# A change to a kernel

A Trainium2 kernel in raw Bass. Each change is traced through the code before it is run; then its result is given, and at the end why.

## The inputs

The reference program's inputs, by name, type and shape:

~~~text
L0_attn_x: float32 [16, 512, 128]
L0_attn_qkv_w: float32 [384, 128]
L0_attn_qkv_b: float32 [384]
L0_attn_proj_w: float32 [128, 128]
L0_attn_proj_b: float32 [128]
L0_ffn_router_w: float32 [160, 128]
L0_ffn_expert_bias: float32 [160]
L0_ffn_w_gate: float32 [160, 64, 128]
L0_ffn_w_down: float32 [160, 128, 64]
L0_ffn_w_gate_shared: float32 [64, 128]
L0_ffn_w_down_shared: float32 [128, 64]
L0_c: float32 [16, 128]
L0_wmod: float32 [128, 768]
~~~

## The kernel

This version passes the check below. Parts that the changes do not touch are left out, as marked.

~~~python
from contextlib import ExitStack
import concourse.bass as bass
import concourse.mybir as mybir
from concourse.alu_op_type import AluOpType as ALU
F32, BF16, I32, U32 = mybir.dt.float32, mybir.dt.bfloat16, mybir.dt.int32, mybir.dt.uint32
ACT = mybir.ActivationFunctionType
AX = mybir.AxisListType
P = 128
NB, S, D = 16, 512, 128
NT = S // P
H, HD = 16, 8
NE, TOPK, INTER = 160, 8, 64
GRP = 4
LATE = 14
SPAN = S * TOPK // P
NPAGE1 = NE + LATE * SPAN
NPAGE = 2 * NE + NB * SPAN
NGRP1, NGRP = NPAGE1 // GRP, NPAGE // GRP
PCOL1 = -(-LATE * SPAN // P)
PCOL = PCOL1 - (-(NB - LATE) * SPAN // P)
SLOTS = 8
MAXROW = 48
Q_RUNS = ((0, (0, 0, 0)), (3, (1, 1)), (5, (2,)))
K_RUNS = ((0, (0, 1, 2)), (3, (0, 1)), (5, (0,)))
EPS = 1e-5
SCALE = 1.0 / HD ** 0.5
NEG = -3.0e38
WROW = INTER + D
PACK = GRP * INTER + GRP * D // 2
TAKEN = float(2 ** 18)
TILES = 8
# ... lines 32 to 38 stand in the diff
    def done(self, ins, name):
        assert self.names[self.k % len(self.names)] == name, (name, self.names[self.k % len(self.names)])
        self.k += 1
        ins.then_inc(self.sem, 1)
    def wait(self, eng, name, n):
        wait(eng, self.sem, n * len(self.names) + self.names.index(name) + 1)
def wait(eng, sem, value):
    if value > 0:
        eng.wait_ge(sem, value)
def merge(*streams):
    timed = []
    for order, (steps, start, end, *lag) in enumerate(streams):
        share = (end - start) / len(steps)
        for k, step in enumerate(steps):
            for j, (name, f) in enumerate(step.items()):
                at = start + share * (k + 0.5 + j * (lag[0] if lag else 0.9) / max(len(step) - 1, 1))
                timed.append((at, order, k, j, {name: f}))
    return [t[-1] for t in sorted(timed, key=lambda t: t[:4])]
def run(eng_name, eng, steps):
    for step in steps:
        if eng_name in step:
            step[eng_name](eng)
def build(nc, x, wts, brow, wexp, wpack, wds, const, constb, restb, out):
    with ExitStack() as ctx:
        def sb(name, shape, dt=F32):
            return ctx.enter_context(nc.sbuf_tensor(name, shape, dt))
        def sem(name):
            return ctx.enter_context(nc.semaphore(name))
        qd = nc.dram_tensor("q_stacks", (NB, 2, 64, 8 * S), BF16, kind="Internal").ap()
        kd = nc.dram_tensor("k_stacks", (NB, 2, 64, 8 * S), BF16, kind="Internal").ap()
        pages = nc.dram_tensor("pages", (NPAGE * P, D), F32, kind="Internal").ap()
        results = nc.dram_tensor("results", (NPAGE * P, D), F32, kind="Internal").ap()
        eb_d = nc.dram_tensor("eb_parts", (1, 3 * NE), BF16, kind="Internal").ap()
        ends_d = nc.dram_tensor("page_ends", (1, NB * NE), F32, kind="Internal").ap()
        table_d = nc.dram_tensor("page_table", (PCOL * P,), I32, kind="Internal").ap()
        nw = wts.shape[1]
        w_all = sb("w_all", [P, nw])
        col = {}
        at = 0
        for name, width in (("wq", D), ("wqr", D), ("wk", D), ("wkr", D), ("wv", D), ("wp", D), ("rw", NE),
                            ("wmod", 6 * D), ("cT", NB), ("wgs", INTER), ("bq", 1), ("bqr", 1), ("bk", 1),
                            ("bkr", 1), ("bp", 1), ("bv", 1)):
            col[name] = w_all[:, at:at + width]
            at += width
        assert at == nw
        eb_row = sb("eb_row", [1, NE])
        eb_part = sb("eb_part", [3, NE], BF16)
        wds_sb = sb("wds_sb", [P, D])
        c_all = sb("c_all", [P, const.shape[1]])
        cosT, sinT = c_all[:, 0:S], c_all[:, S:2 * S]
        ident = c_all[:, 2 * S:2 * S + P]
        iota_e = c_all[:, 2 * S + P:2 * S + P + NE]
        page_no = c_all[:, 2 * S + P + NE:2 * S + P + NE + PCOL]
        cb_all = sb("cb_all", [P, 10 * P], BF16)
        identb, upper, onesb, pick_lo, pick_hi, late = (cb_all[:, i * P:(i + 1) * P] for i in range(6))
        mask_w = cb_all[:, 6 * P:10 * P]
        shelf = sb("shelf", [P, 10, S], BF16)
        part = {"q": shelf[:, 0:3, :], "k": shelf[:, 3:6, :]}
        masked, rest_rows = shelf[:, 6:8, :], shelf[:, 8:10, :]
        work = sb("work", [P, 6, S])
        ones_row = sb("ones_row", [1, P])
        zero_row = sb("zero_row", [1, NE])
        mhalf = sb("mhalf", [P, NT])
        silu_c = sb("silu_c", [P, NB])
        sig_c = sb("sig_c", [P, NB])
        mod = sb("mod", [P, 6, NB])
        gsign = sb("gsign", [P, 2, NB])
        gabs = sb("gabs", [P, 2, NB])
        gneg = sb("gneg", [P, 2, NB])
        ga_bp = sb("ga_bp", [P, NB])
        bpv = sb("bpv", [P, 1])
        xr = sb("xr", [P, NB * NT, D])
        vh = sb("vh", [P, NB, S])
        qm = sb("qm", [P, 2, 2, S], BF16)
        km = sb("km", [P, 2, 2, S], BF16)
        qe = sb("qe", [P, 2, 2, S], BF16)
        ke = sb("ke", [P, 2, 2, S], BF16)
        prob = sb("prob", [P, 20, S])
        v_ext = sb("v_ext", [P, NT, H, 32])
        stat = sb("stat", [P, NT, 6])
# ... lines 119 to 121 left out
        xn = work[:, 0, :].rearrange("p (t d) -> p t d", d=D)
# ... lines 123 to 129 left out
        onorm = sb("onorm", [P, NT, D])
# ... lines 131 to 136 left out
        xn2 = sb("xn2", [P, NT, D])
        h2T = sb("h2T", [P, S])
        h2 = sb("h2", [P, NT, D])
        logit = sb("logit", [P, NT, NE])
        free_rows = sb("free_rows", [P, GRP, D])
        logit_cut = on_att[:, :, :].rearrange("p a t -> p (a t)")[:, 0:NT * NE].rearrange("p (t k) -> p t k", k=NE)
        chosen = sb("chosen", [P, NT, NE], BF16)
        v8 = sb("v8", [P, NT, TOPK])
        i8 = sb("i8", [P, NT, TOPK], U32)
        j8 = sb("j8", [P, NT, TOPK], U32)
        hit = sb("hit", [P, NT, TOPK, TOPK])
        pos8 = sb("pos8", [P, NT, TOPK])
        sg = sb("sg", [P, NT, TOPK])
        sg_sum = sb("sg_sum", [P, NT])
        pos_s = sb("pos_s", [P, NT * TOPK], U32)
        pos_all = sb("pos_all", [P, NB, NT * TOPK], U32)
        wts_all = sb("wts_all", [P, NB, NT * TOPK])
        step_p = sb("step_p", [P, 2, NE])
        place = xn2[:, :, :].rearrange("p t d -> p (t d)")[:, 0:2 * NE].rearrange("p (t k) -> p t k", k=NE)
        junk = on_att[:, :, :].rearrange("p a t -> p (a t)").bitcast(BF16)[:, 0:TOPK * NE] \
            .rearrange("p (k e) -> p k e", k=TOPK)
# ... lines 158 to 168 left out
        s_w, s_const, s_x, s_zero, s_set, s_zfill, s_rest = (
            sem(n) for n in ("s_w", "s_const", "s_x", "s_zero", "s_set", "s_zfill", "s_rest"))
        s_modd, s_modp, s_moda = sem("s_modd"), sem("s_modp"), sem("s_moda")
        s_eb, s_ebd = sem("s_eb"), sem("s_ebd")
        pre_d = Events(sem("pre_d"), ["stats", "aggr", "var", "xn", "q_a", "q_b", "q", "k_a", "k_b", "k"])
        pre_g = Events(sem("pre_g"), ["rstd", "q_rest", "q_3", "k_rest", "k_3"])
        pre_a = Events(sem("pre_a"), ["hT", "q_1", "q_2", "k_1", "v", "k_2"])
        pre_p = Events(sem("pre_p"), ["T", "q_a", "q_b", "k_a", "k_b", "v"])
        s_store = {"q": sem("s_store_q"), "k": sem("s_store_k")}
        s_mxp, s_mxd = sem("s_mxp"), sem("s_mxd")
        fin_d = Events(sem("fin_d"), ["m1", "rest", "m2", "m3"])
        s_finp, s_fina, s_mstore = sem("s_finp"), sem("s_fina"), sem("s_mstore")
        s_ldm = [sem(f"s_ldm{c}") for c in range(4)]
        s_lde = [sem(f"s_lde{c}") for c in range(4)]
        s_exp, s_exa = sem("s_exp"), sem("s_exa")
        s_pv, s_ov, s_ot, s_rd, s_on, s_vx = (sem(n) for n in ("s_pv", "s_ov", "s_ot", "s_rd", "s_on", "s_vx"))
        post_p = Events(sem("post_p"), ["onT", "proj", "attT", "h2T", "log0", "log1", "cnt", "bc", "z0", "z1", "h2"])
        post_a = Events(sem("post_a"), ["onT", "att", "h2T", "h2T_keep", "log0", "log1", "sig", "bc", "h2"])
        post_d = Events(sem("post_d"), ["x1", "stats", "aggr", "var", "xn", "v8", "i8", "cut", "chosen",
# ... lines 188 to 190 left out
                                        "pos_s", "pos_all", "wts", "same"])
        post_g = Events(sem("post_g"), ["rstd", "hit", "four", "two", "wts"])
        s_scat = sem("s_scat")
        s_ends = sem("s_ends")
        s_tab, s_tabd, s_pos = [sem("s_tab1"), sem("s_tab2")], [sem("s_tabd1"), sem("s_tabd2")], sem("s_pos")
        s_new = sem("s_new")
# ... lines 197 to 200 left out
        def plain_rows(e, n):
            for w, d in enumerate((qd, kd)):
                e.dma_start(d[bass.ds(n, 1), :, MAXROW:64].rearrange("o a r (g t) -> (r g) (o a) t", t=S),
                            rest_rows[:, w:w + 1, :].broadcast_to([P, 2, S])).then_inc(s_rest, 16)
        setup = [
            {"sp": lambda e: [
                e.dma_start(xr[:, 0:NT, :], x[0].rearrange("(t p) d -> p t d", p=P)).then_inc(s_x, 16),
                e.dma_start(w_all[:, :], wts).then_inc(s_w, 16),
# ... lines 209 to 230 left out
            {"act": lambda e: [e.wait_ge(s_w, 16),
                               e.activation(sig_c[:, :], col["cT"], ACT.Exp, scale=-1.0).then_inc(s_moda, 1)]},
            {"dve": lambda e: [e.wait_ge(s_moda, 1),
# ... lines 234 to 237 left out
                               e.tensor_tensor(silu_c[:, :], sig_c[:, :], col["cT"], ALU.mult).then_inc(s_modd, 1)]},
            {"pe": lambda e: [e.wait_ge(s_modd, 3),
                              [e.matmul(MB[:, j * NB:(j + 1) * NB], col["wmod"][:, j * D:(j + 1) * D], silu_c[:, :],
# ... lines 241 to 243 left out
            {"dve": lambda e: [
# ... lines 245 to 247 left out
                e.tensor_scalar(gsign[:, :, :], mod[:, 2::3, :], 0.0, 2.0, ALU.is_ge, ALU.mult).then_inc(s_modd, 1),
                e.tensor_scalar(gneg[:, :, :], mod[:, 2::3, :], -1.0, 0.25, ALU.mult, ALU.max).then_inc(s_modd, 1),
# ... lines 250 to 252 left out
                e.scalar_tensor_tensor(out=mod[:, 2::3, :], in0=gsign[:, :, :], scalar=-1.0, in1=gabs[:, :, :],
                                       op0=ALU.add, op1=ALU.mult).then_inc(s_modd, 1),
# ... lines 255 to 257 left out
                e.tensor_scalar(ga_bp[:, :], mod[:, 2, :], bpv[:, 0:1], None, ALU.mult).then_inc(s_modd, 1)]},
            {"dve": lambda e: [
                e.wait_ge(s_const, 80),
                e.tensor_scalar(rows[:, 0, 1, :], iota_e[0:1, :], float(P), float(P), ALU.mult, ALU.add).then_inc(s_set, 1),
# ... lines 262 to 275 left out
        def xtile(n, t):
            return xr[:, bass.ds(n * NT + t, 1), :].rearrange("p o d -> p (o d)")
        def seq(n):
            return xr[:, bass.ds(n * NT, NT), :]
        def mcol(j, n):
            return mod[:, j, bass.ds(n, 1)]
# ... lines 282 to 294 left out
        def clear(e, z):
            dst = pages[bass.ds(z * (ZG * GRP * P), ZG * GRP * P), :].rearrange("(b p r) c -> p b (r c)", b=ZG, p=P)
            src = free_rows[:, :, :].rearrange("p (o r) c -> p o (r c)", o=1).broadcast_to([P, ZG, GRP * D])
# ... lines 298 to 306 left out
        def pre(n):
            steps = []
            def ln(e):
                if n in X_DONE:
                    e.wait_ge(s_x, X_DONE[n])
                pre_p.wait(e, "T", n - 1)
# ... lines 313 to 327 left out
            def norm(e, half):
                if half == 0:
                    pre_g.wait(e, "rstd", n)
                    pre_p.wait(e, "T", n - 1)
                for t in (2 * half, 2 * half + 1):
                    last = e.tensor_scalar(xn[:, t, :], xtile(n, t), mv[:, t, 0:1], rstd[:, t:t + 1],
                                           ALU.subtract, ALU.mult)
                if half == 1:
                    pre_d.done(last, "xn")
            def tr(e):
# ... lines 338 to 345 left out
                pre_p.done(last, "T")
            def modulate(e):
                pre_p.wait(e, "T", n)
                if n == 0:
                    e.wait_ge(s_modd, MODDONE)
                pre_a.done(e.activation(hT[:, :], MA[:, :], ACT.Identity, bias=mcol(0, n), scale=mcol(1, n)), "hT")
# ... lines 352 to 354 left out
            for w, prev in (("q", None), ("k", "q")):
# ... lines 356 to 361 left out
                def rope_a(e, w=w):
# ... lines 363 to 365 left out
                    pre_d.done(e.scalar_tensor_tensor(out=rot_a[:, :], in0=MA[:, :], scalar=col["b" + w], in1=cosT,
                                                      op0=ALU.add, op1=ALU.mult), w + "_a")
# ... lines 368 to 370 left out
                def rope_b(e, w=w):
                    pre_p.wait(e, w + "_b", n)
                    pre_d.done(e.scalar_tensor_tensor(out=rot_b[:, :], in0=MA[:, :], scalar=col["b" + w + "r"],
                                                      in1=sinT, op0=ALU.add, op1=ALU.mult), w + "_b")
# ... lines 375 to 378 left out
                def part1(e, w=w):
                    pre_d.wait(e, w, n)
                    wait(e, s_store[w], 16 * 6 * n)
                    pre_a.done(e.activation(part[w][:, 0, :], full[:, :], ACT.Identity), w + "_1")
# ... lines 383 to 387 left out
                def part2(e, w=w):
                    pre_g.wait(e, w + "_rest", n)
                    pre_a.done(e.activation(part[w][:, 1, :], rest[:, :], ACT.Identity), w + "_2")
# ... lines 391 to 394 left out
                def store(e, w=w):
                    pre_g.wait(e, w + "_3", n)
                    stacks = (qd if w == "q" else kd)[bass.ds(n, 1)].rearrange("o a r (g t) -> (o a) r g t", t=S)
                    for first, parts in (Q_RUNS if w == "q" else K_RUNS):
                        m = len(parts)
                        for par in range(2):
                            dst = stacks[par, first * 8:(first + m) * 8].rearrange("(s r) g t -> (r g) s t", s=m)
                            src = part[w][par * 64:(par + 1) * 64, parts[0]:parts[0] + (1 if w == "q" else m), :]
                            e.dma_start(dst, src.broadcast_to([64, m, S]) if w == "q" and m > 1 else src) \
# ... lines 404 to 415 left out
            def v_keep(e):
                pre_p.wait(e, "v", n)
                pre_a.done(e.activation(vh[:, bass.ds(n, 1), :].rearrange("p o t -> p (o t)"), MA[:, :],
                                        ACT.Identity), "v")
# ... lines 420 to 439 left out
        def max_unit(n, g):
# ... lines 441 to 454 left out
            def reduce(e):
# ... lines 456 to 458 left out
                for h, i, c0 in pieces:
                    last = e.tensor_tensor_reduce(
                        out=masked[:, g % 2, c0:c0 + (i + 1) * P], in0=MX[g % 2][:, c0:c0 + (i + 1) * P],
                        in1=mask_w[:, S - (i + 1) * P:S], scale=1.0, scalar=NEG, op0=ALU.add, op1=ALU.max,
# ... lines 463 to 465 left out
        def max_end(n):
            def split(e):
# ... lines 468 to 470 left out
                fin_d.done(e.tensor_scalar(rmax_part[:, 0, :], flat, -1.0, None, ALU.mult), "m1")
                fin_d.wait(e, "m1", n)
                fin_d.done(e.scalar_tensor_tensor(out=rmax_rest[:, :], in0=flat, scalar=-1.0,
                                                  in1=rmax_part[:, 0, :], op0=ALU.mult, op1=ALU.subtract), "rest")
# ... lines 475 to 486 left out
            def keep(e):
                e.wait_ge(s_finp, n + 1)
                wait(e, s_mstore, 32 * n)
                e.activation(rmax_T[:, :], ma_b[0:64, 0:3 * P], ACT.Identity).then_inc(s_fina, 1)
            def store(e):
                wait(e, s_fina, n + 1)
                for par in range(2):
                    dst = qd[bass.ds(n, 1), par].rearrange("o r t -> (o r) t")[MAXROW:MAXROW + 3, :]
# ... lines 495 to 498 left out
        def stack(d, n, c):
            return d[bass.ds(n, 1)].rearrange("o a r t -> (o a r) t")[:, 2 * c * S:(2 * c + 2) * S]
# ... lines 501 to 511 left out
        def exp_unit(n, g):
# ... lines 513 to 525 left out
            def hide(e, pick, at):
# ... lines 527 to 531 left out
                if m == 2:
                    over = over.rearrange("p (m q) -> p m q", m=1).broadcast_to([P // 2, 2, P // 2])
# ... lines 534 to 541 left out
            def expo(e):
# ... lines 543 to 546 left out
                e.activation(prob[:, slot, :], ST[g % 3][:, :], ACT.Exp, scale=SCALE).then_inc(s_exa, 1)
# ... lines 548 to 558 left out
        def attend(q):
            n, c = divmod(q, 4)
            def vx(e):
# ... lines 562 to 565 left out
                e.activation(v_ext[:, :, 4 * c:4 * c + 4, 0:HD],
                             vh[:, bass.ds(n, 1), :].rearrange("p o (t h d) -> p (o t) h d", t=NT, d=HD)
                             [:, :, 4 * c:4 * c + 4, :], ACT.Identity).then_inc(s_vx, 1)
# ... lines 569 to 580 left out
            def take(e):
                e.wait_ge(s_pv, 4 * n + c + 1)
                wait(e, s_ot, 4 * n + c - 1)
                e.activation(oT[:, c % 2, :], PV[:, :], ACT.Identity).then_inc(s_ov, 1)
# ... lines 585 to 589 left out
            def norm(e):
# ... lines 591 to 597 left out
                e.tensor_tensor(onorm[:, :, 32 * c:32 * c + 32].rearrange("p t (g d) -> p t g d", g=4),
                                heads[:, :, :, 0:HD],
                                rden[:, :, :].rearrange("p t (g o) -> p t g o", o=1)
                                .broadcast_to([P, NT, 4, HD]), ALU.mult).then_inc(s_on, 1)
# ... lines 602 to 604 left out
        def core(i):
# ... lines 606 to 611 left out
            while todo_m or todo_e:
# ... lines 613 to 636 left out
        def scatter(e, n, t, k):
# ... lines 638 to 641 left out
            e.indirect_dma_start(
                out=pages, in_=h2[:, t, :], in_offset=None,
                out_offset=bass.IndirectOffsetOnAxis(ap=pos_s[:, t * TOPK + k:t * TOPK + k + 1], axis=0),
            ).then_inc(s_scat, 16)
        def ends_store(e, n):
            post_d.wait(e, "endp", n)
            e.dma_start(ends_d[:, bass.ds(n * NE, NE)], endp[:, n % 2, :]).then_inc(s_ends, 16)
        def over_rank(a):
            return a[:, :, :].rearrange("p t (k o) -> p t k o", o=1).broadcast_to([P, NT, TOPK, TOPK])
        def over_place(a):
            return a[:, :, :].rearrange("p t (o k) -> p t o k", o=1).broadcast_to([P, NT, TOPK, TOPK])
        def post(n):
            steps = []
            P_, A_, D_, G_ = post_p, post_a, post_d, post_g
# ... lines 656 to 661 left out
            def on_keep(e):
                P_.wait(e, "onT", n)
                D_.wait(e, "at1", n - 1)
                A_.done(e.activation(onT, MB[:, :], ACT.Identity), "onT")
# ... lines 666 to 669 left out
            def gate(e):
                P_.wait(e, "proj", n)
                A_.done(e.activation(att, MB[:, :], ACT.Identity, bias=ga_bp[:, bass.ds(n, 1)],
                                     scale=mcol(2, n)), "att")
            steps.append({"pe": proj, "act": gate})
# ... lines 675 to 679 left out
            def residual(e):
                P_.wait(e, "attT", n)
                D_.done(e.tensor_tensor(seq(n), seq(n), MB[:, :].rearrange("p (t d) -> p t d", d=D), ALU.add), "x1")
# ... lines 683 to 697 left out
            def norm(e, half):
                if half == 0:
                    G_.wait(e, "rstd", n)
                for t in (2 * half, 2 * half + 1):
                    last = e.tensor_scalar(xn2[:, t, :], xtile(n, t), mv2[:, t, 0:1], rstd2[:, t:t + 1],
                                           ALU.subtract, ALU.mult)
# ... lines 704 to 710 left out
            def modulate(e):
                P_.wait(e, "h2T", n)
                A_.done(e.activation(h2T[:, :], MB[:, :], ACT.Identity, bias=mcol(3, n), scale=mcol(4, n)), "h2T")
                wait(e, s_vx, 4 * (n + 1))
                A_.done(e.activation(vh[:, bass.ds(n, 1), :].rearrange("p o t -> p (o t)"), MB[:, :],
                                     ACT.Identity, bias=mcol(3, n), scale=mcol(4, n)), "h2T_keep")
            steps.append({"dve": lambda e: norm(e, 0)})
            steps += [{"dve": lambda e: norm(e, 1)}, {"pe": turn, "act": modulate}]
            for half in range(2):
# ... lines 720 to 729 left out
                def route_keep(e, half=half):
# ... lines 731 to 733 left out
                    A_.done(e.activation(logit[:, 2 * half:2 * half + 2, :],
                                         MB[:, 0:2 * NE].rearrange("p (t k) -> p t k", k=NE), ACT.Identity),
# ... lines 736 to 770 left out
            def sig(e):
                D_.wait(e, "v8", n)
                G_.wait(e, "hit", n - 1)
                A_.done(e.activation(sg[:, :, :], v8[:, :, :], ACT.Exp, scale=-1.0), "sig")
            def weigh(e):
                A_.wait(e, "sig", n)
                D_.done(e.tensor_scalar(sg[:, :, :], sg[:, :, :], 1.0, None, ALU.add), "w1")
                D_.wait(e, "w1", n)
                D_.done(e.reciprocal(sg[:, :, :], sg[:, :, :]), "w2")
                D_.wait(e, "w2", n)
                D_.done(e.tensor_reduce(sg_sum[:, :], sg[:, :, :], AX.X, ALU.add), "w3")
                D_.wait(e, "w3", n)
                D_.done(e.tensor_scalar(sg_sum[:, :], sg_sum[:, :], 1e-9, None, ALU.add), "w4")
                D_.wait(e, "w4", n)
                D_.done(e.reciprocal(sg_sum[:, :], sg_sum[:, :]), "w5")
            steps.append({"pe": count, "act": sig, "dve": weigh})
            now, then = n % 2, (n + 1) % 2
            paging = (
                ("total", lambda e: e.tensor_tensor(total[:, :], fill[:, :], MB[0:1, 0:NE], ALU.add)),
                ("newp_i", lambda e: e.tensor_scalar(newp_i[:, :], total[:, :], -0.5 - P / 2, 1.0 / P, ALU.add, ALU.mult)),
# ... lines 791 to 794 left out
                ("jump", lambda e: e.scalar_tensor_tensor(out=rows[:, now, 0, :], in0=curd[:, :], scalar=float(P),
                                                          in1=rows[:, now, 1, :], op0=ALU.mult, op1=ALU.subtract)),
                ("filled", lambda e: e.tensor_scalar(filled[:, :], fill[:, :], -float(P), None, ALU.add)),
                ("fill", lambda e: e.scalar_tensor_tensor(out=fill[:, :], in0=newp[:, :], scalar=-float(P),
                                                          in1=total[:, :], op0=ALU.mult, op1=ALU.add)),
                ("curd1", lambda e: e.scalar_tensor_tensor(out=curd[:, :], in0=endp[:, now, :], scalar=float(P),
                                                           in1=rows[:, now, 1, :], op0=ALU.mult, op1=ALU.subtract)),
                ("curd2", lambda e: e.scalar_tensor_tensor(out=curd[:, :], in0=newp[:, :], scalar=0.0, in1=curd[:, :],
                                                           op0=ALU.is_gt, op1=ALU.mult)),
                ("open", lambda e: e.tensor_tensor(rows[:, then, 1, :], rows[:, now, 1, :], curd[:, :], ALU.add)))
            def restart(e):
# ... lines 806 to 809 left out
                e.tensor_scalar(rows[:, now, 1, :], iota_e[0:1, :], float(P), float((NPAGE1 + 1) * P), ALU.mult, ALU.add) \
# ... lines 811 to 832 left out
            def spread_keep(e):
                P_.wait(e, "bc", n)
                D_.wait(e, "place1", n - 1)
                A_.done(e.activation(page_bc[:, :, :].rearrange("p a k -> p (a k)"), MB[:, 0:2 * NE],
                                     ACT.Identity), "bc")
# ... lines 838 to 841 left out
            for half in range(2):
# ... lines 843 to 854 left out
                def where(e, half=half):
                    z = MB[:, 0:2 * NE].rearrange("p (t k) -> p t k", k=NE)
                    wide = [page_bc[:, a:a + 1, :].broadcast_to([P, 2, NE]) for a in range(2)]
                    P_.wait(e, f"z{half}", n)
                    A_.wait(e, "bc", n)
                    D_.done(e.scalar_tensor_tensor(out=step_p[:, :, :], in0=z, scalar=TAKEN, in1=wide[0],
                                                   op0=ALU.is_ge, op1=ALU.mult), f"step{half}")
# ... lines 862 to 884 left out
            def back_keep(e):
                P_.wait(e, "h2", n)
                wait(e, s_scat, 16 * NT * TOPK * n)
                A_.done(e.activation(h2[:, :, :], MB[:, :].rearrange("p (t d) -> p t d", d=D), ACT.Identity), "h2")
            steps.append({"pe": back, "act": back_keep})
            def keep(e):
                D_.wait(e, "pos1", n)
                wait(e, s_scat, 16 * NT * TOPK * n)
                D_.done(e.tensor_scalar(pos_s[:, :], pos8[:, :, :].rearrange("p t k -> p (t k)"), -TAKEN, None, ALU.add), "pos_s")
                D_.done(e.tensor_scalar(pos_all[:, bass.ds(n, 1), :].rearrange("p o k -> p (o k)"),
                                        pos8[:, :, :].rearrange("p t k -> p (t k)"), -TAKEN, None, ALU.add), "pos_all")
                D_.done(e.scalar_tensor_tensor(out=sg[:, :, :], in0=sg[:, :, :], scalar=2.5,
                    in1=sg_sum[:, :].rearrange("p (t o) -> p t o", o=1).broadcast_to([P, NT, TOPK]),
                    op0=ALU.mult, op1=ALU.mult), "wts")
                G_.wait(e, "hit", n - 1)
                G_.wait(e, "wts", n - 1)
                D_.wait(e, "at1", n)
                D_.done(e.tensor_tensor(hit[:, :, :, :], over_rank(j8), over_place(i8), ALU.is_equal), "same")
            def same(e):
                D_.wait(e, "same", n)
                G_.done(e.tensor_tensor(hit[:, :, :, :], hit[:, :, :, :], over_place(sg), ALU.mult), "hit")
# ... lines 906 to 911 left out
                G_.done(e.tensor_tensor(wts_all[:, bass.ds(n, 1), :].rearrange("p o (k c) -> p (o k) c", c=1),
                                        flat[:, :, 0:1], flat[:, :, 1:2], ALU.add), "wts")
            steps.append({"dve": keep, "pool": same})
            return steps
        def scatters(n):
            return [{"pool": lambda e, t=t, k=k: scatter(e, n, t, k)} for t in range(NT) for k in range(TOPK)]
# ... lines 918 to 928 left out
        s_gbd, s_gbp, s_gba = (sem(n) for n in ("s_gbd", "s_gbp", "s_gba"))
        s_shu, s_sha, s_shw, s_shd, s_shx = (sem(n) for n in ("s_shu", "s_sha", "s_shw", "s_shd", "s_shx"))
        ones_sq = xn[:, 0, :]
        diag4 = hT[:, :].rearrange("p (a d) -> p a d", a=4)
        gb_half = [t[:, :, :, :].rearrange("p a h t -> p (a h t)").bitcast(F32).rearrange("p (n d) -> p n d", d=D)
# ... lines 934 to 936 left out
        def gate_step(q):
            def dg(e):
# ... lines 939 to 943 left out
                for a in range(4):
                    last = e.tensor_scalar(diag4[:, a, :], ident, mod[:, 5, 4 * q + a:4 * q + a + 1], None, ALU.mult)
# ... lines 946 to 953 left out
            def take(e):
# ... lines 955 to 958 left out
                e.activation(gb_half[half][:, at:at + 4, :].rearrange("p a d -> p (a d)"), MA[:, :],
                             ACT.Identity).then_inc(s_gba, 1)
            return {"dve": dg, "pe": mm, "act": take}
        hs = [rot_a, rot_b]
        wds_g = [full[:, 0:D], full[:, D:2 * D]]
        SH_UP, SH_DOWN = bank[5], [bank[6], bank[5]]
        def shared():
            up_steps, down_steps = [], []
            for m in range(NB // 2):
# ... lines 968 to 983 left out
                def scale(e, m=m, b=b):
# ... lines 985 to 988 left out
                    for half in range(2):
                        rows_ = slice(64 * half, 64 * half + 64)
                        last = e.tensor_tensor(wds_g[b][rows_, :], wds_sb[rows_, :], gb(2 * m + half)[rows_, :], ALU.mult)
                    last.then_inc(s_shw, 1)
                def down(e, m=m, b=b):
                    e.wait_ge(s_sha, m + 1)
                    e.wait_ge(s_shw, m + 1)
                    for t in range(NT):
                        for half in range(2):
                            rows_ = slice(64 * half, 64 * half + 64)
                            last = e.matmul(SH_DOWN[half][:, t * D:(t + 1) * D], hs[b][rows_, t * P:(t + 1) * P],
                                            wds_g[b][rows_, :], start=True, stop=True)
                    last.then_inc(s_shd, 1)
                def add(e, m=m, b=b):
                    e.wait_ge(s_shd, m + 1)
                    for half in range(2):
                        e.tensor_tensor(seq(2 * m + half), seq(2 * m + half),
                                        SH_DOWN[half][:, :].rearrange("p (t d) -> p t d", d=D), ALU.add) \
                         .then_inc(s_shx, 1)
                up_steps.append({"pe": up, "act": act, "dve": scale})
# ... lines 1009 to 1062 left out
        x_two = [arena[:, BASE[h] + HALFD * GRP * WROW:][:, 0:2 * GRP * D] for h in range(2)] \
# ... lines 1064 to 1068 left out
        y8 = vh[:, :, :].rearrange("p n t -> p (n t)").rearrange("p (i k d) -> p i k d", i=TILES, k=TOPK)
        o_sb = oT[:, :, :].rearrange("p a t -> p (a t)").rearrange("p (i d) -> p i d", d=D)
        s_wl = [sem(f"s_wl{g}") for g in range(DEEP)]
        s_xl = [sem(f"s_xl{m}") for m in range(SLOT)]
        s_ys = [sem(f"s_ys{r}") for r in range(2)]
        s_T, s_XD, s_XA, s_G, s_H, s_Y, s_YD, s_YA = (sem(n) for n in ("s_T", "s_XD", "s_XA", "s_G", "s_H", "s_Y", "s_YD", "s_YA"))
        LAST = NB - 1
        SETS = ((0, LATE, 0, PCOL1), (LATE, NB, PCOL1, PCOL))
        TABDONE = [2 * (last - first) + 2 for _, _, first, last in SETS]
        def table(k):
# ... lines 1079 to 1110 left out
            def expert(e):
                e.wait_ge(done, 2 * (c1 - c0))
                e.scalar_tensor_tensor(out=small[:, 2, c0:c1], in0=small[:, 1, c0:c1], scalar=-float(NE),
                                       in1=small[:, 0, c0:c1], op0=ALU.mult, op1=ALU.add).then_inc(done, 1)
                e.wait_ge(done, 2 * (c1 - c0) + 1)
                e.tensor_scalar(table_i[:, c0:c1], small[:, 2, c0:c1], float(P), float((NE - 1) * P), ALU.mult, ALU.min) \
# ... lines 1117 to 1129 left out
        NSTEP, FIRST, SPREAD = NGRP // 2, 15, 16
        def b_rows(d, m):
            return d[bass.ds(m * 2 * GRP * P, 2 * GRP * P), :].rearrange("(g p q) d -> p g (q d)", g=2, q=GRP)
# ... lines 1133 to 1139 left out
        def w_down(G, j):
            half = slice(64 * (j % 2), 64 * (j % 2) + 64)
            at = GRP * INTER + (j // 2) * D
            return w_in[G % DEEP][half, j, INTER:WROW] if entry(G) is not None else w_flat[G % DEEP][half, at:at + D]
        def weights_in(G):
            return 16 * sum(1 if entry(g) is None else GRP for g in range(G % DEEP, G + 1, DEEP))
        def b_load(e, k):
            at = entry(4 * k)
            if at is not None:
                _, wrow = nc.values_load_multi_w_load_instructions(
                    tab[0:1, bass.ds(at, 4 * GRP)], engines=[mybir.EngineType.SP],
                    min_val=0, max_val=(NE - 1) * P,
                    skip_runtime_bounds_check_because="every entry is a count, at least 0, and cut at the last expert")
            for g in range(4):
# ... lines 1154 to 1161 left out
                else:
                    for j in range(GRP):
                        e.dma_start(w_in[G % DEEP][:, j, :], wexp[bass.ds(wrow[g * GRP + j], P), :]) \
# ... lines 1165 to 1167 left out
        def rows_in(e, m):
            if m >= NSTEP:
# ... lines 1170 to 1173 left out
            if 2 * m == NGRP1:
                e.wait_ge(s_scat, 16 * NT * TOPK * NB)
            e.dma_start(x_two[m % SLOT].rearrange("p (g c) -> p g c", g=2), b_rows(pages, m)).then_inc(s_xl[m % SLOT], 16)
        def y_store(e, m):
            e.wait_ge(s_YD, m + 1)
            e.wait_ge(s_YA, m + 1)
            e.dma_start(b_rows(results, m), y_sb[:, m % 2, :, :].rearrange("p (g j) d -> p g (j d)", g=2)) \
             .then_inc(s_ys[m % 2], 16)
        def b_step(m):
            def tr(e):
                e.wait_ge(s_xl[m % SLOT], 16 * (m // SLOT + 1))
                if m == 0:
                    e.wait_ge(s_mxd, NB * 4 * UNITS)
                wait(e, s_XD, m)
                wait(e, s_XA, m)
                for two in range(2):
                    for q in range(GRP):
                        last = e.transpose(TX[two][:, :].rearrange("d (p q) -> d q p", q=GRP)[:, q, :],
                                           x_two[m % SLOT][:, (two * GRP + q) * D:(two * GRP + q + 1) * D], ident)
                last.then_inc(s_T, 1)
            def xt(e, two, s_mine):
                e.wait_ge(s_T, m + 1)
                wait(e, s_G, m - 1)
                if m == 1:
                    e.wait_ge(s_tabd[0], TABDONE[0])
                dst = x_T[m % 2][:, two * GRP * P:(two + 1) * GRP * P]
                if two == 0 and m < SWITCH:
                    e.tensor_copy(dst, TX[two][:, :]).then_inc(s_mine, 1)
                else:
                    wait(e, s_mine, m)
                    e.activation(dst, TX[two][:, :], ACT.Identity).then_inc(s_mine, 1)
            def gate(e, m=m - 1):
                e.wait_ge(s_XD, m + 1)
                e.wait_ge(s_XA, m + 1)
                wait(e, s_H, m)
                for two in range(2):
                    G = 2 * m + two
                    e.wait_ge(s_wl[G % DEEP], weights_in(G))
                    for j in range(GRP):
                        half, at = 64 * (j % 2), two * GRP // 2 + j // 2
                        last = e.matmul(GT[half:half + 64, at * P:(at + 1) * P], w_gate(G, j),
                                        x_T[m % 2][:, (two * GRP + j) * P:(two * GRP + j + 1) * P],
                                        start=True, stop=True)
                last.then_inc(s_G, 1)
            def silu(e, m=m - 1):
                e.wait_ge(s_G, m + 1)
                wait(e, s_Y, m)
                e.activation(h_g, GT[:, :], ACT.Silu).then_inc(s_H, 1)
            def down(e, m=m - 2):
                e.wait_ge(s_H, m + 1)
                wait(e, s_YD, m)
                wait(e, s_YA, m)
                for two in range(2):
                    for j in range(GRP):
                        half, at = 64 * (j % 2), two * GRP // 2 + j // 2
                        last = e.matmul(YP[j % 2][:, at * D:(at + 1) * D], h_g[half:half + 64, at * P:(at + 1) * P],
                                        w_down(2 * m + two, j), start=True, stop=True)
                last.then_inc(s_Y, 1)
            def y_out(e, par, s_mine, m=m - 2):
                e.wait_ge(s_Y, m + 1)
                wait(e, s_ys[m % 2], 16 * (m // 2))
                dst = y_sb[:, m % 2, par::2, :]
                src = YP[par][:, :].rearrange("p (j d) -> p j d", d=D)
                if par == 0 and m < SWITCH:
                    e.tensor_copy(dst, src).then_inc(s_mine, 1)
                else:
                    wait(e, s_mine, m)
                    e.activation(dst, src, ACT.Identity).then_inc(s_mine, 1)
            steps = []
            if m < NSTEP:
                even, odd = (lambda e: xt(e, 0, s_XD)), (lambda e: xt(e, 1, s_XA))
                steps.append({"pe": tr, "dve": even, "act": odd} if m < SWITCH else
                             {"pe": tr, "act": lambda e: [even(e), odd(e)]})
            if 0 <= m - 2 < NSTEP:
                even_y, odd_y = (lambda e: y_out(e, 0, s_YD)), (lambda e: y_out(e, 1, s_YA))
                steps.append({"pe": down, "dve": even_y, "act": odd_y} if m - 2 < SWITCH else
                             {"pe": down, "act": lambda e: [even_y(e), odd_y(e)]})
            if 0 <= m - 1 < NSTEP:
                steps.append({"pe": gate, "act": silu})
            if 0 <= m - 2 < NSTEP:
                steps.append({"act": lambda e: y_store(e, m - 2)})
# ... lines 1255 to 1261 stand in the diff
                e.wait_ge(s_pos, 5)
            for r in range(2):
                e.wait_ge(s_ys[r], 16 * ready)
            for t in range(NT):
                i, T = (n * NT + t) % TILES, n * NT + t
                if T < TILES:
                    e.wait_ge(s_shu, T + 1)
                sum_d.wait(e, "sum", T - TILES)
                for k in range(TOPK):
                    if k % 2 == 0:
                        e.wait_ge(s_Y, min(NGRP, NE // GRP + (T * TOPK + k) // 3) // 2)
                    e.indirect_dma_start(
# ... lines 1274 to 1285 stand in the diff
            sum_d.done(e.tensor_tensor(o_sb[:, i, :], o_sb[:, i, :], gb(n), ALU.mult), "gate")
            sum_d.wait(e, "gate", T)
            sum_d.done(e.tensor_tensor(o_sb[:, i, :], o_sb[:, i, :], xtile(n, t), ALU.add), "fin")
        def put(e, T):
            sum_d.wait(e, "fin", T)
            n, t, i = T // NT, T % NT, T % TILES
            e.dma_start(out[bass.ds(n, 1), t * P:(t + 1) * P, :].rearrange("o p d -> p (o d)"), o_sb[:, i, :]) \
             .then_inc(s_o[i], 16)
        def spread_rows(e):
            t = [buf.rearrange("p (n k) -> p n k", k=NT * TOPK).bitcast(I32)
                 for buf in (work[:, 0, :], work[:, 1, :], work[:, 2, :])]
            p_ = pos_all[:, :, :].bitcast(I32)
            e.wait_ge(s_gbp, 4)
            e.tensor_scalar(t[0], p_, 9, 9, ALU.logical_shift_right, ALU.logical_shift_left).then_inc(s_pos, 1)
            e.tensor_scalar(t[1], p_, 127, 2, ALU.bitwise_and, ALU.logical_shift_left).then_inc(s_pos, 1)
            e.tensor_scalar(t[2], p_, 7, 3, ALU.logical_shift_right, ALU.bitwise_and).then_inc(s_pos, 1)
            e.wait_ge(s_pos, 3)
# ... lines 1303 to 1308 stand in the diff
                    e.wait_ge(s_pv, 4 * NB - 1 + h)
                    if h == 0:
                        e.wait_ge(s_scat, 16 * NT * TOPK * LATE)
                    rows_in(e, h)
                    b_load(e, h)
                rows_in(e, 2)
                rows_in(e, 3)
                table_in(e, 0)
                stored = 0
                for k in range(2, NGRP // 4):
                    if k == 6:
                        run(name, e, table(1)[:1])
                    if k == NE // GRP // 4:
                        e.wait_ge(s_tab[0], 48)
                    if k == 20:
                        run(name, e, table(1)[1:])
# ... lines 1325 to 1331 stand in the diff
                    put(e, T)
                for i in range(TILES):
                    e.wait_ge(s_o[i], 16 * NB * NT // TILES)
            if name == "pool":
                for n in range(NB):
                    gathers(e, n)
            if name in ("pe", "dve", "act"):
                for m in range(FIRST, NSTEP + 2):
# ... lines 1340 to 1350 stand in the diff
        def beside(steps, first):
            def step(e, f, steps_done):
                wait(e, s_T, steps_done)
                f(e)
            return [{"pool": lambda e, f=st["pool"], g=(first + 13 * k // len(steps)) // 2: step(e, f, g)}
                    for k, st in enumerate(steps)]
        shared_at = {}
        for k, st in enumerate(shared()):
            shared_at.setdefault(SPREAD + 1 + 7 * k // 8, []).append(st)
        def tail():
            return merge((core(NB), 0.0, 0.15, 0.95), (post(NB - 2)[HALF:], 0.0, 0.22, 0.6), (scatters(NB - 3)[SHARE:], 0.0, 0.2),
                         (post(NB - 1), 0.25, 0.7, 0.6), (beside(scatters(NB - 2), 0), 0.24, 0.62),
                         (beside(scatters(NB - 1), 15), 0.71, 1.0),
                         ([st for m in range(FIRST) for st in b_step(m)], 0.13, 1.0, 0.0))
        def program(name):
            def f(e):
                norm, turned = ({k: f for k, f in pre(0)[2].items() if (k == "dve") == first} for first in (True, False))
                run(name, e, setup[:2] + pre(0)[:1] + setup[2:4] + [pre(0)[1], norm] + setup[4:6] + [turned] + setup[6:])
                for i in range(-2, NB):
                    run(name, e, turn_a(i))
                run(name, e, tail())
                experts(e, name)
            return f
        block = ctx.enter_context(nc.Block())
        block.sync(program("sp"))
        block.gpsimd(program("pool"))
        block.tensor(program("pe"))
        block.vector(program("dve"))
        block.scalar(program("act"))
def kernel(L0_attn_x, L0_attn_qkv_w, L0_attn_qkv_b, L0_attn_proj_w, L0_attn_proj_b, L0_ffn_router_w,
           L0_ffn_expert_bias, L0_ffn_w_gate, L0_ffn_w_down, L0_ffn_w_gate_shared, L0_ffn_w_down_shared,
           L0_c, L0_wmod):
    import ml_dtypes
    import numpy as np
    import concourse.bacc as bacc
    from concourse.bass_utils import run_bass_kernel_spmd
    a = lambda v: np.asarray(v)
    qkv_w, qkv_b = a(L0_attn_qkv_w), a(L0_attn_qkv_b)
    h2, par, d = np.arange(8), np.arange(2), np.arange(HD)
    order = ((2 * h2[None, None, :] + par[:, None, None]) * HD + d[None, :, None]).reshape(-1)
    turned = ((2 * h2[None, None, :] + par[:, None, None]) * HD + ((d + HD // 2) % HD)[None, :, None]).reshape(-1)
    wq, wk, wv = qkv_w[0:D], qkv_w[D:2 * D], qkv_w[2 * D:3 * D]
    bq, bk, bv = qkv_b[0:D], qkv_b[D:2 * D], qkv_b[2 * D:3 * D]
    wts = np.concatenate([
        wq[order].T, wq[turned].T, wk[order].T, wk[turned].T, wv.T, a(L0_attn_proj_w).T, a(L0_ffn_router_w).T,
        a(L0_wmod), a(L0_c).T, a(L0_ffn_w_gate_shared).T, bq[order][:, None], bq[turned][:, None],
        bk[order][:, None], bk[turned][:, None], a(L0_attn_proj_b)[:, None], bv[:, None]], axis=1)
    wg, wd = a(L0_ffn_w_gate).transpose(0, 2, 1), a(L0_ffn_w_down).transpose(0, 2, 1)
    wexp = np.concatenate([wg, np.concatenate([wd, wd], axis=1)], axis=2).reshape(NE * P, WROW)
    gates = wg.reshape(NE // GRP, GRP, P, INTER).transpose(0, 2, 1, 3).reshape(NE * P // GRP, GRP * INTER)
    downs = wd.reshape(NE // GRP, GRP // 2, P, D).transpose(0, 2, 1, 3).reshape(NE * P // GRP, GRP * D // 2)
    wpack = np.concatenate([gates, downs], axis=1)
    freqs = (1.0 / 10000.0 ** (np.arange(HD // 2, dtype=np.float32) / np.float32(HD // 2))).astype(np.float32)
    angle = np.arange(S, dtype=np.float32)[:, None] * freqs[None, :]
    dd = order % HD
    cos = np.cos(angle).astype(np.float32).T[dd % (HD // 2)]
    sin = np.sin(angle).astype(np.float32).T[dd % (HD // 2)] * np.where(dd < HD // 2, -1.0, 1.0)[:, None]
    column = np.arange(PCOL)
    page_no = np.where(column < PCOL1, NE + column * P, NPAGE1 + NE + (column - PCOL1) * P)[None, :] + np.arange(P)[:, None]
    const = np.concatenate([cos, sin, np.eye(P), np.tile(np.arange(NE), (P, 1)), page_no], axis=1).astype(np.float32)
    r, c = np.arange(P)[:, None], np.arange(P)[None, :]
    pick_lo = np.tile(np.eye(P // 2, P), (2, 1))
    late = np.where(np.arange(P // 2)[:, None] > np.arange(P)[None, :], -1e9, 0.0)
    cut = P // 2 + P * np.arange(NT)
    at = np.arange(S)
    q_rest, k_rest = np.zeros((64 - MAXROW, S)), np.ones((64 - MAXROW, S))
    q_rest[3:3 + NT] = np.where(at[None, :] < cut[:, None], -1e9, 0.0)
    k_rest[3:3 + NT] = at[None, :] >= cut[:, None]
    restb = np.concatenate([np.repeat(q_rest, 8, axis=0), np.repeat(k_rest, 8, axis=0)], axis=1).astype(ml_dtypes.bfloat16)
    constb = np.concatenate([np.eye(P), (r < c) + TAKEN * (r == c), np.ones((P, P)), pick_lo, np.roll(pick_lo, P // 2, axis=1), np.tile(late, (2, 1)),
                             np.zeros((P, S - P)),
                             np.where(c > r, -1e9, 0.0)], axis=1).astype(ml_dtypes.bfloat16)
    arrays = {"x": a(L0_attn_x), "wts": wts, "brow": a(L0_ffn_expert_bias)[None, :],
              "wexp": wexp, "wpack": wpack, "wds": np.concatenate([a(L0_ffn_w_down_shared).T] * 2, axis=0), "const": const, "constb": constb, "restb": restb}
    arrays = {k: np.ascontiguousarray(v) for k, v in arrays.items()}
    nc = bacc.Bacc("TRN2", target_bir_lowering=False, num_devices=1)
    ins = [nc.dram_tensor(k, v.shape, mybir.dt.from_np(v.dtype), kind="ExternalInput").ap()
           for k, v in arrays.items()]
    out = nc.dram_tensor("out", (NB, S, D), F32, kind="ExternalOutput").ap()
    build(nc, *ins, out)
    return run_bass_kernel_spmd(nc, [arrays], core_ids=[0]).results[0]["out"]
~~~

## The check

Each version is built for the chip and then run in the instruction-level simulator with its race detector on. The run must end, and the outputs must be finite and agree with the reference within bounds. A version can fail by a data race, a semaphore race, a deadlock, NaN or inf, wrong values, a read of memory that it has not written, or a refusal by the build. The simulator fills memory that was never written with NaN and refuses most reads of bytes that still belong to an earlier tile.

## Change 1, to the kernel above

~~~diff
--- before.py
+++ after.py
@@ -32,7 +32,7 @@
 DEEP = 10
 SLOT = 3
 SWITCH = 28
-PUTS = 64
+PUTS = 80
 class Events:
     def __init__(self, sem, names):
         self.sem, self.names, self.k = sem, names, 0
@@ -1255,7 +1255,8 @@
             return steps
         s_gt = [sem(f"s_gt{i}") for i in range(TILES)]
         s_o = [sem(f"s_o{i}") for i in range(TILES)]
-        sum_d = Events(sem("sum_d"), ["mul", "sum", "gate", "fin"])
+        s_weighed = sem("s_weighed")
+        sum_d = Events(sem("sum_d"), ["sum", "gate", "fin"])
         def gathers(e, n):
             ready = (NE // GRP if n < LATE else 2 * NE // GRP) // 4 + SPAN // GRP // 4 * (n + 1)
             if n == 0:
@@ -1274,12 +1275,18 @@
                         out=y8[:, i, k, :], out_offset=None, in_=results[0:ready * 4 * GRP * P, :],
                         in_offset=bass.IndirectOffsetOnAxis(ap=pos_all[:, n, t * TOPK + k:t * TOPK + k + 1], axis=0),
                     ).then_inc(s_gt[i], 16)
+        def weigh(e, T):
+            n, t, i = T // NT, T % NT, T % TILES
+            e.wait_ge(s_gt[i], 16 * TOPK * (T // TILES + 1))
+            if T == 0:
+                post_g.wait(e, "wts", LAST)
+            for k in range(TOPK):
+                last = e.activation(y8[:, i, k, :], y8[:, i, k, :], ACT.Identity,
+                                    scale=wts_all[:, n, t * TOPK + k:t * TOPK + k + 1])
+            last.then_inc(s_weighed, 1)
         def combine(e, T):
             n, t, i = T // NT, T % NT, T % TILES
-            weights = wts_all[:, bass.ds(n, 1), t * TOPK:(t + 1) * TOPK].rearrange("p o (k c) -> p (o k) c", c=1)
-            e.wait_ge(s_gt[i], 16 * TOPK * (T // TILES + 1))
-            sum_d.done(e.tensor_tensor(y8[:, i, :, :], y8[:, i, :, :], weights.broadcast_to([P, TOPK, D]), ALU.mult), "mul")
-            sum_d.wait(e, "mul", T)
+            e.wait_ge(s_weighed, T + 1)
             wait(e, s_o[i], 16 * (T // TILES))
             sum_d.done(e.tensor_reduce(o_sb[:, i, :], y8[:, i, :, :].rearrange("p k d -> p d k"), AX.X, ALU.add), "sum")
             sum_d.wait(e, "sum", T)
@@ -1303,6 +1310,8 @@
             e.tensor_tensor(t[0], t[0], t[1], ALU.add).then_inc(s_pos, 1)
             e.wait_ge(s_pos, 4)
             e.tensor_tensor(p_, t[0], t[2], ALU.add).then_inc(s_pos, 1)
+        def weigh_at(T):
+            return 30 + 7 * (T + 1) // 4
         def experts(e, name):
             if name == "sp":
                 for h in range(2):
@@ -1325,7 +1334,7 @@
                         table_in(e, 1)
                         e.wait_ge(s_tab[1], 48)
                     b_load(e, k)
-                    while PUTS + 13 * stored // 4 < 4 * (k + 1) and stored < NB * NT:
+                    while PUTS + 7 * stored // 2 < 4 * (k + 1) and stored < NB * NT:
                         put(e, stored)
                         stored += 1
                 for T in range(stored, NB * NT):
@@ -1340,11 +1349,19 @@
                     run(name, e, b_step(m))
                     if m in shared_at:
                         run(name, e, shared_at[m])
+                    if name == "act":
+                        for T in range(NB * NT):
+                            if weigh_at(T) == m:
+                                weigh(e, T)
                     if m == SPREAD and name == "dve":
                         post_g.wait(e, "wts", LAST)
                         spread_rows(e)
                     if m == SWITCH + 2:
                         run(name, e, table(1) if name == "dve" else [])
+            if name == "act":
+                for T in range(NB * NT):
+                    if weigh_at(T) >= NSTEP + 2:
+                        weigh(e, T)
             if name == "dve":
                 for T in range(NB * NT):
                     combine(e, T)
~~~

### Trace

1. The hunks, in order.
 - `PUTS` goes from 64 to 80.
 - New semaphore `s_weighed`; `sum_d` loses the name "mul" and keeps "sum", "gate", "fin".
 - New `weigh(e, T)`: eight ACT activations in place on `y8[:, i, k, :]`, scaled by columns of `wts_all`, then one increment. `combine` loses the `s_gt` wait, the multiply and its "mul" wait, and gains a wait for `s_weighed`.
 - New `weigh_at(T) = 30 + 7 * (T + 1) // 4`.
 - The SP put condition becomes `PUTS + 7 * stored // 2 < 4 * (k + 1)`.
 - ACT calls `weigh` inside the m loop and again after it.

2. Constants. SPAN = 512*8/128 = 32, NPAGE1 = 160+448 = 608, NPAGE = 832, NGRP = 208, NSTEP = 104. The loop runs m = 15 to 105. T runs 0 to 63, TILES = 8.

3. `sum_d` counting. `wait` computes n*3+index+1. "sum" of T=0 is 1, "gate" 2, "fin" 3; T=63 gives 190, 191, 192. `combine` issues the three in that order, so the assertion in `done` holds. `gathers` calls `sum_d.wait(e, "sum", T - TILES)`: T=7 gives -3+1 = -2 and is skipped, T=8 gives 1, the sum of T=0. Every user goes through names, and no printed line waits for "mul" any longer.

4. Operands of `weigh`. `y8[:, i, k, :]` is [128,128] F32 in SBUF; `wts_all[:, n, c:c+1]` is [128,1] F32 in SBUF. The Trainium skill's ScalarE page allows scale as a [128,1] pointer operand and computes func(scale*in+bias). The code already gives Identity a pointer scale (`scale=mcol(2, n)`). Column t*8+k matches the removed `t * TOPK:(t + 1) * TOPK` view, so the product is the same, in fp32. Identity is listed among the cheap functions and needs no special table beside Silu.

5. Who writes `wts_all` before ACT reads it? The Pool add marked "wts". At T=0 ACT waits `post_g.wait(e, "wts", LAST)`, which covers all sixteen n. `weigh` calls are issued in rising T, so the T=0 wait precedes all others. Closed.

6. Who writes `y8` before ACT reads it? Eight gathers per tile, each +16 on `s_gt[i]`. T=0 waits 128, T=8 waits 256, T=63 waits 128*8 = 1024, the full total. Could gathers for T+8 fill the count for T? They are issued only after "sum" of T, which follows `s_weighed >= T+1`, which follows `weigh(T)`. No mixed counts.

7. From ACT's write to DVE's read. The increment sits on the eighth activation; the skill's tensor page calls the ACT queue strict FIFO, and the PSUM page says engine-attached increments fire on completion. DVE waits for T+1 and only ACT increments, one per tile: T=0 gives 1, T=63 gives 64. The reduce is therefore ordered after all eight. The next overwrite by DMA waits for that sum, so the write-after-read is also closed. Each activation touches a distinct k, so no ACT instruction reads an ACT neighbour's output.

8. What went with the removed lines? The `s_gt` wait also ordered DVE after the gathers; it is now transitive through ACT. The "mul" wait joined a DVE write to a DVE read; that write is gone. The `s_o` wait before writing `o_sb` stays. The "sum" to "gate" to "fin" waits stay, so `gb(n)` and `xtile` reads still come after a DVE wait for a later DVE completion than the shared adds.

9. Does each tile get weighed exactly once? T=0: 31; T=1: 33; T=8: 30+63//4 = 45; T=42: 30+301//4 = 105; T=43: 30+77 = 107, at least 106. So T=0..42 fall in the loop and 43..63 after it. All values are distinct and rising, so order is kept.

10. Can `weigh(T)` on ACT wait for work that ACT issues later? The gather for n needs both `s_ys` at 16*ready. n=0: ready = 10+2 = 12, so stores m=0..23; store 23 is in `b_step(25)`, before 31. In general the last store comes at step 25+4n, against first weighing at 31+7n. T=42, n=10: ready 32, store 63, step 65, before 105. n=14 and 15 need stores 99 and 103 and are weighed after the loop. Closed.

11. The gather's `s_Y` wait. T=0, k=6: 21. T=42, k=6: (40+342//3)//2 = 77, which is `down` of m=76 in `b_step(78)`. PE's `down` needs `s_H` and the YD/YA counts from ACT's earlier steps only, and ACT is at 105. The margin starts near nine steps and grows.

12. Slot recycling, T=8 at m=45: gather 8 waits for sum 0, DVE `combine(0)` waits for `weigh(0)` at 31. DVE reaches `combine` after its last b_step work (m-2 < 28, so m=29) and `table(1)` at m=30. ACT has not met a DVE-dependent weigh by then, since T=0..7 need no sum. Does `table(1)` hang on SP? SP runs its part at k == 6 and at k == 20, before any put: `put(0)` needs 80 < 4(k+1), first true at k=20, after that block. No cycle.

13. Puts against loads. SP blocks in `put(T)` until `weigh(T)`. T=0: k=20, groups to 83 loaded, gates to m=41 supplied; weighing needs `b_step(31)`, with gate 30. T=10: 80+35 = 115 < 4(k+1) gives k=28, groups to 115, m to 57; weighing at 30+77//4 = 49. T=36: 206 < 208 at k=51, all loads issued; weighing at 94. T=37: 209, after the loop. Row loads inside `b_load` fall partly in lines left out; the printed prologue (rows 0..3 before k=2) and the weight supply leave about eight steps of margin.

14. The reverse wait: `combine(8)` needs `s_o[0] >= 16`, so `put(0)`. `weigh(16)` at 30+119//4 = 59 needs sum 8, so `put(0)`. SP reaches `put(0)` at k=20, when weights for steps up to 41 are loaded; PE cannot reach step 59 before SP has passed it. For T=40, weigh at 101 needs `put(24)`: 80+84 = 164, k=41, long before the loads for step 100. No cycle.

15. Space and semaphores: no new SBUF or PSUM tensor; one semaphore more, against the 256 on the core, of which some are reserved.

16. Weighing. The riskiest addition is ACT stopping for `s_gt` amid steps on which PE, SP stores and gathers depend; steps 10 to 14 close it by `weigh_at` lying behind the stores and by the puts' later start. The riskiest access is ACT's in-place write of `y8`, closed by `s_weighed` before the sum and the sum before the next gather. The forecast is a pass.

Verdict before the run: it passes the check (chance of passing: 90 in 100).

### Result

The version passed the check. It also gave the right result on a Trainium2 chip.

## Why change 1 passed

A near version deadlocked:

~~~text
DeadlockException: Deadlock detected!
simulate(): machine quiescent with 5 timeline(s) still parked — deadlock:
  Core 0: DVE waits for ACT, ACT waits for PE, PE waits for SP, SP waits for DVE.
  Core 0: DVE is stuck at I-25966 (EventSemaphore, just before kernel.py:1291): s_weighed (Sem199) is 11 and must be >= 12. ACT I-29725 (Activation, kernel.py:1284) would add 1, but comes 19 instructions after I-29697, where ACT is stuck; 52 more instructions would add to it.
[cut]
~~~

From that version to this one:

~~~diff
--- before.py
+++ after.py
@@ -33,5 +33,5 @@
 SLOT = 3
 SWITCH = 28
-PUTS = 64
+PUTS = 80
 class Events:
     def __init__(self, sem, names):
@@ -1335,5 +1335,5 @@
                         e.wait_ge(s_tab[1], 48)
                     b_load(e, k)
-                    while PUTS + 13 * stored // 4 < 4 * (k + 1) and stored < NB * NT:
+                    while PUTS + 7 * stored // 2 < 4 * (k + 1) and stored < NB * NT:
                         put(e, stored)
                         stored += 1
~~~

The place most likely to break is the loop SP, DVE, ACT, PE. `put(e, T)` holds SP until "fin" of T. That follows DVE's `e.wait_ge(s_weighed, T + 1)`, then ACT's `weigh(T)` after `b_step(weigh_at(T))`. ACT's `silu` in that step needs PE's gate of one step less, and so the expert weights that SP loads.

The near version shows the limit. Its message has `s_weighed` at 11 with 12 needed, so `weigh(11)` is missing. `weigh_at(11)` = 30 + 84//4 = 51, whose gate, m = 50, reads groups 100 and 101. With `PUTS = 64` and `13 * stored // 4`, put 11 is allowed at 64 + 35 = 99 < 100, after `b_load(24)`, with only groups 0 to 99 requested. SP stops there; the message's circle is the same. The message does not name the load on which PE waits: page rows also come from SP, partly in lines left out, so PE may stop on them before this gate. By the same count, puts 7 to 10 still fit.

`PUTS = 80` and `7 * stored // 2` delay put 11 until 80 + 38 = 118 < 120, after `b_load(29)`: groups 0 to 119 are requested, m up to 59. The slope 7/2 groups per tile equals `weigh_at`'s 7/4 steps of two groups, so the lead no longer shrinks. This rule comes from the code and the message. The data side holds through `s_gt`, `s_weighed` and the "sum" wait before reuse of `y8`.

The trace in hindsight. Step 13 decided it: it counted puts against weight loads and gates, the very circle of the near version, with correct numbers for T = 0, 10, 36 and 37. One statement is false. Step 11 says "the YD/YA counts from ACT's earlier steps only"; for `par == 0 and m < SWITCH` the `s_YD` increments come from DVE, so only the `s_YD` counts past 28 are ACT's. The conclusion stands, since DVE finishes these at m = 29, before `combine`. Step 13's remark on row loads rested partly on left-out lines, and step 12 did not see all of `table(1)`; the pass settles both against a hang here.

To carry over. When work on one engine's queue is moved so that another queue's output stores wait for it, compare, item by item, the loads issued before each blocking store with the loads that the moved work needs, including whether both schedules advance at the same rate.
